# A change to a kernel

A Trainium2 kernel in raw Bass. Each change is traced through the code before it is run; then its result is given, and at the end why.

## The inputs

The reference program's inputs, by name, type and shape:

~~~text
x: float32 [4, 512, 512]
ctx_2048: float32 [4, 64, 512]
mask_BxSxS2_ff0: float32 [4, 512, 64]
g_xattn: float32 [2]
g_ffn: float32 [2]
L0_xattn_wq: float32 [512, 2048]
L0_xattn_wk: float32 [512, 512]
L0_xattn_wv: float32 [512, 512]
L0_xattn_wo: float32 [2048, 512]
L0_xattn_wk_ctx: float32 [512, 512]
L0_xattn_wv_ctx: float32 [512, 512]
L0_xattn_q_norm_w: float32 [128]
L0_xattn_k_norm_w: float32 [128]
L0_ffn_gate_w: float32 [16, 512]
L0_ffn_w_gate: float32 [16, 512, 352]
L0_ffn_w_up: float32 [16, 512, 352]
L0_ffn_w_down: float32 [16, 352, 512]
L0_ffn_sw_gate: float32 [512, 704]
L0_ffn_sw_up: float32 [512, 704]
L0_ffn_sw_down: float32 [704, 512]
L1_xattn_wq: float32 [512, 512]
L1_xattn_bq: float32 [512]
L1_xattn_wk: float32 [512, 512]
L1_xattn_bk: float32 [512]
L1_xattn_wv: float32 [512, 512]
L1_xattn_bv: float32 [512]
L1_xattn_wo: float32 [512, 512]
L1_xattn_bo: float32 [512]
L1_ffn_w1: float32 [2048, 512]
L1_ffn_g1: float32 [512]
L1_ffn_w2: float32 [2048, 512]
L1_ffn_g2: float32 [512]
L1_ffn_w3: float32 [512, 2048]
L1_ffn_g3: float32 [2048]
~~~

## The kernel

This version passes the check below. Parts that the changes do not touch are left out, as marked.

~~~python
from contextlib import ExitStack
import numpy as np
import concourse.bass as bass
from concourse import mybir
F32 = mybir.dt.float32
F32R = mybir.dt.float32r
BF16 = mybir.dt.bfloat16
F16 = mybir.dt.float16
I32 = mybir.dt.int32
ALU = mybir.AluOpType
ACT = mybir.ActivationFunctionType
AX = mybir.AxisListType
P = 128
B = 4
L = 512
D = 512
KD = D // P
NT = B * L // P
BT = L // P
T = 64
HD = 128
KVH = 4
GH = 4
KEYS = T + L
E = 16
TOPK = 4
I = 352
IS = 704
CAP = 256
# ... lines 30 to 42 left out
        self.eng, self.sem, self.before, self.count = eng, sem, 0, 0
    def base(self, before):
        self.before, self.count = before, 0
# ... lines 46 to 50 left out
class Scope:
    def __init__(self, nc, ctx, stage):
        self.nc, self.ctx, self.stage, self.sems = nc, ctx, stage, []
# ... lines 54 to 57 left out
    def sb(self, name, shape, dt=F32):
        return self.ctx.enter_context(self.nc.sbuf_tensor(f"{self.stage}_{name}", shape, dt))
    def ps(self, name, shape, dt=F32):
        return self.ctx.enter_context(self.nc.psum_tensor(f"{self.stage}_{name}", shape, dt))
    def sem(self, name):
        self.sems.append(self.nc.alloc_semaphore(f"{self.stage}_{name}"))
        return self.sems[-1]
def hold(eng):
    eng.nop(nofuse=True)
def mm3(pe, out, lhs_hi, lhs_lo, rhs_hi, rhs_lo, first, last):
    pe.matmul(out, lhs_hi, rhs_lo, start=first, stop=False)
    pe.matmul(out, lhs_lo, rhs_hi, start=False, stop=False)
    return pe.matmul(out, lhs_hi, rhs_hi, start=False, stop=last)
def attention0_stage(nc, x, ident, tri, gates, xT, xh, xl, next_weights, next_loaded, xn_dram, x_in, ctx_in, wq_in, wk_in, wv_in, wo_in, wkc_in, wvc_in, qw_in, kw_in, g_xattn, g_ffn,
# ... lines 72 to 170 left out
    with ExitStack() as ctx:
        s_ = Scope(nc, ctx, "a0")
        raw = s_.sb("raw", [P, KD, 512])
# ... lines 174 to 199 left out
        ssc, msc, src = (s_.sb(n, [P, 2, KVH]) for n in ("ssc", "msc", "src"))
# ... lines 201 to 220 left out
        TR = s_.ps("TR", [P, 2, 512])
# ... lines 222 to 250 left out
        SPLIT = KEYS // 2
        def pair(t, h):
            at = 0 if keys(t) <= 512 else 512 - SPLIT
            return S[:, 2 * (h % 2):2 * (h % 2) + 2].rearrange("p a n -> p (a n)")[:, at:at + keys(t)]
        def tok(t):
# ... lines 256 to 258 left out
        def rows(kt):
            return T if kt == 0 else P
        with nc.Block() as block:
            @block.sync
            def _(sp):
                def load_pair(g, dst, first_in, second_in, sem):
                    for a, src in enumerate((first_in, second_in)):
                        sp.dma_start(dst[:, :, a], src[:, bass.ds(g * HD, HD)].rearrange("(k p) n -> p k n", p=P)).then_inc(sem, 16)
                def load_q(g):
                    sp.dma_start(raw[:], wq_in[:, bass.ds(g * GH * HD, GH * HD)].rearrange("(k p) n -> p k n", p=P)).then_inc(raw_loaded, 16)
                def load_o(g):
                    sp.dma_start(raw[:], wo_in[bass.ds(g * GH * HD, GH * HD), :].rearrange("(k p) n -> p k n", p=P)).then_inc(raw_loaded, 16)
# ... lines 271 to 292 left out
                sp.dma_start(ident[:], consts["ident"]).then_inc(ident_loaded, 16)
# ... lines 294 to 325 left out
                for s in range(SLOTS):
# ... lines 327 to 346 left out
                    for i in range(3):
# ... lines 348 to 352 left out
                        if (s, i) in TERNS:
                            n = TERNS[s, i]
                            sp.wait_ge(piece_used, PIECES + n + 1)
                            store_tern(n)
                            load_piece(PIECES + n + 2)
                    if s == NEXT_WEIGHTS_SLOT:
                        sp.wait_ge(xlo_ready, s + 4)
                        for j, src in enumerate(next_weights):
                            for k in range(KD):
                                sp.dma_start(xT[:, k, L + j * IS:L + (j + 1) * IS], src[k * P:(k + 1) * P]).then_inc(next_loaded[j][k], 16)
                    if s == TOTAL_SLOT:
                        sp.wait_ge(total_ready, 1)
                        sp.dma_start(total_dram, thr[:]).then_inc(total_stored, 16)
                        sp.wait_ge(total_stored, 16)
                        sp.dma_start(pw[:, 0, 0:3 * P], total_dram.rearrange("p j -> (p j)").partition_broadcast(P)).then_inc(total_loaded, 16)
                        sp.wait_ge(mean_ready, 1)
# ... lines 369 to 379 left out
            def _(act):
                act.wait_ge(ident_loaded, 16)
                act.activation(ident_b[:], ident[:], ACT.Copy).then_inc(half_ready, 1)
                def do(name, i, s, m):
                    if name == "z":
                        act.wait_ge(ctx_turned, i + 1)
                        act.activation(ctxT[i], TR[:, TR_USE["Z", i, 0][0]].rearrange("p (k t) -> p k t", k=KD),
                                       ACT.Copy).then_inc(ctx_copied, 1)
                    if name == "r" and s < SLOTS and row(s, 5, i) is not None:
                        t = row(s, 5, i)
                        act.wait_ge(xn_turned, t + 1)
                        act.activation(xT[:, :, tok(t)], TR[:, TR_USE["R", t, 0][0]].rearrange("p (k t) -> p k t", k=KD),
                                       ACT.Copy).then_inc(xT_ready, 1)
                    if name == "u" and (s == BEGIN or s % PERIOD == PERIOD - 3):
                        t = 0 if s == BEGIN else s + 3
                        if live(t, 0):
                            act.wait_ge(wkv_loaded, 32 * (t // PERIOD + 1))
                            until(act, kv_full, tile, t - 1, m)
                            act.activation(wkvh[:], wkv.rearrange("p k a n -> p k (a n)"), ACT.Copy).then_inc(kvh_ready, 1)
# ... lines 399 to 403 left out
                    if name == "h":
                        act.wait_ge(ck_turned, i + 1)
                        act.activation(kcT[:, i], TR[:, TR_USE["H", i, 0][0]].rearrange("p (h n) -> p h n", h=KVH), ACT.Copy).then_inc(ck_copied, 1)
                    if name == "d":
                        act.wait_ge(cv_full, i + 1)
                        act.activation(vc[:, i], A[:, A_USE["G", i, 0][0]], ACT.Copy).then_inc(cv_copied, 1)
# ... lines 410 to 412 left out
                    if name == "L" and s == SLOTS:
                        act.wait_ge(xT_ready, PERIOD + BT)
                        for k in (0, 2):
                            act.activation(xh[:, k:k + 2], xT[:, k:k + 2, 0:L], ACT.Copy).then_inc(xh_ready, 1)
                    if name == "w" and (s == BEGIN or s % PERIOD in (1, PERIOD - 2)):
                        part = 1 if s % PERIOD == 1 else 0
                        t = 0 if s == BEGIN else s + (2, -1)[part]
                        if live(t, 0):
                            until(act, raw_loaded, loads(part), t, m)
                            until(act, (q_full, wo_full)[part], (tile, opened)[part], t - 1, m)
                            for k in range(KD):
                                act.activation(whi[:, part, k], raw[:, k], ACT.Copy).then_inc(whi_ready, 1)
# ... lines 425 to 428 left out
                    if name == "x" and live(s, 3):
# ... lines 430 to 433 left out
                        act.activation(xch[:, t % 2], xT[:, :, tok(t)], ACT.Copy).then_inc(xhi_ready, 1)
# ... lines 435 to 446 left out
                    if name == "g" and live(s, -1):
                        t = s - 1
                        until(act, p_turned, turn(i), t, m)
                        act.activation(pT[0:rows(i), i % 2], TR[0:rows(i), TR_USE["P", t, i][0]], ACT.Copy).then_inc(pT_ready, 1)
                    if name == "o" and live(s, -1):
                        t = s - 1
                        until(act, o_full, tile, t, m)
                        act.activation(oth[:], A[:, A_USE["V", t, 0][0]], ACT.Copy).then_inc(o_hi, 1)
                    if name == "k" and live(s, 1):
                        t = s + 1
                        until(act, k_turned, tile, t, m)
                        act.activation(kT[:, par(t), key_cols(t)], TR[:, TR_USE["K", t, 0][0], 0:P], ACT.Copy).then_inc(kT_ready, 1)
                    if name == "t" and live(s, 1):
                        t = s + 1
                        until(act, q_turned, tile, t, m)
                        act.activation(qT[:, t % 2], TR[:, TR_USE["T", t, 0][0]], ACT.Copy).then_inc(qT_ready, 1)
                    if name == "v" and live(s, 2):
# ... lines 464 to 468 left out
                        act.activation(vf[:, par(t), 1 + t % BT], bank[:, HD:2 * HD], ACT.Copy).then_inc(kv_act, 1)
# ... lines 470 to 478 left out
            def _(ve):
                ve.memset(mhalf[:], -0.5).then_inc(tab_ready, 1)
                ve.memset(heps[:], HD * 1e-6).then_inc(tab_ready, 1)
                def do(name, i, s, m):
# ... lines 483 to 494 left out
                    if name == "X" and row(s, 5, i) is not None:
# ... lines 496 to 502 left out
                        ve.tensor_scalar(xn[:, u], x[:, t % PERIOD], mv[:, u, 0:1], rstd[:, u:u + 1], ALU.subtract, ALU.mult).then_inc(xn_ready, 1)
                    if name == "r":
# ... lines 505 to 507 left out
                        ve.tensor_copy(xT[:, :, tok(t)], S[:, i].rearrange("p (k t) -> p k t", k=KD)).then_inc(xT_ready, 1)
                    if name == "L" and s == SLOTS + 1:
                        for n, k in enumerate((0, 2)):
                            ve.wait_ge(xh_ready, n + 1)
                            ve.tensor_tensor(xl[:, k:k + 2], xT[:, k:k + 2, 0:L], xh[:, k:k + 2].bitcast(F32), ALU.subtract).then_inc(xl_ready, 1)
# ... lines 513 to 516 left out
                    if name == "u":
                        ve.wait_ge(kvh_ready, 1)
                        ve.tensor_tensor(wkvl[:], wkv.rearrange("p k a n -> p k (a n)"), wkvh[:].bitcast(F32), ALU.subtract).then_inc(kvl_ready, 1)
# ... lines 520 to 600 left out
            def _(pool):
                pool.wait_ge(tab_ready, 2)
                def do(name, i, s, m):
# ... lines 604 to 607 left out
                    if name == "w" and (s == BEGIN or s % PERIOD in (1, PERIOD - 2)):
                        part = 1 if s % PERIOD == 1 else 0
                        t = 0 if s == BEGIN else s + (2, -1)[part]
                        if live(t, 0):
                            for k in range(KD):
                                until(pool, whi_ready, chunk(part, k), t, m)
                                pool.tensor_tensor(wlo[:, part, k], raw[:, k], whi[:, part, k].bitcast(F32),
                                                   ALU.subtract).then_inc(wlo_ready, 1)
                    if name == "x" and live(s, 3):
                        t = s + 3
                        until(pool, xhi_ready, tile, t, m)
                        pool.tensor_tensor(xcl[:, t % 2], xT[:, :, tok(t)], xch[:, t % 2].bitcast(F32), ALU.subtract).then_inc(xlo_ready, 1)
# ... lines 620 to 636 left out
                    if name == "u" and s % PERIOD == PERIOD - 3:
                        t = s + 3
                        if live(t, 0):
                            pool.wait_ge(kvh_ready, t // PERIOD + 1)
                            pool.tensor_tensor(wkvl[:], wkv.rearrange("p k a n -> p k (a n)"), wkvh[:].bitcast(F32), ALU.subtract).then_inc(kvl_ready, 1)
                    if name == "c":
# ... lines 643 to 645 left out
                        pool.tensor_tensor(src[:, i], msc[:, i], mhalf[:, 0:KVH], ALU.pow).then_inc(ck_rs, 1)
                        pool.wait_ge(ck_done, i + 1)
                        pool.wait_ge(ck_rs, i + 1)
                        pool.tensor_tensor(kc[:, i], kc[:, i], src[:, i].unsqueeze(2).broadcast_to([P, KVH, HD]), ALU.mult).then_inc(ck_ready, 1)
                walk(pool, POOL_ORDER, do)
            @block.tensor
            def _(pe):
# ... lines 653 to 665 left out
                        sem, count = {"P": (pT_ready, turn(before[2])), "T": (qT_ready, tile), "K": (kT_ready, tile),
                                      "Z": (ctx_copied, tile), "R": (xT_ready, tile), "H": (ck_copied, tile)}[before[0]]
                        until(pe, sem, count, before[1], m)
                    return TR[:, bank]
                def do(name, i, s, m):
# ... lines 671 to 711 left out
                    if name == "S":
# ... lines 713 to 720 left out
                        pieces = [(0, nk)] if nk <= 512 else [(0, SPLIT), (SPLIT, nk)]
# ... lines 722 to 724 left out
                    if name == "W":
# ... lines 726 to 730 left out
                        bank, hq = A[:, A_USE["W", t, 0][0]], slice(i * P, (i + 1) * P)
                        last = mm3(pe, bank, oth[:, hq], otl[:, hq], whi[:, 1, i], wlo[:, 1, i], i == 0, i == GH - 1)
                        if i == GH - 1:
                            last.then_inc(wo_full, 1)
                    if name == "k":
# ... lines 736 to 741 left out
                        for k in (2 * i, 2 * i + 1):
                            last = mm3(pe, bank, xch[:, t % 2, k], xcl[:, t % 2, k], wkvh[:, k], wkvl[:, k], k == 0, k == KD - 1)
                        if i == 1:
                            last.then_inc(kv_full, 1)
                    if name == "q":
# ... lines 747 to 750 left out
                        last = mm3(pe, A[:, A_USE["q", t, 0][0]], xch[:, t % 2, i], xcl[:, t % 2, i], whi[:, 0, i], wlo[:, 0, i],
# ... lines 752 to 754 left out
                    if name == "P":
# ... lines 756 to 761 left out
                        for h in range(GH):
                            last = pe.transpose(bank[:, h * P:(h + 1) * P], pr[t % 2][:, h, c0:c0 + P], ident[:])
                        last.then_inc(p_turned, 1)
                    if name == "V":
# ... lines 766 to 771 left out
                        r, nkt = slice(0, rows(i)), t % BT + 2
# ... lines 773 to 775 left out
                    if name == "K":
                        until(pe, q_ready, tile, t, m)
                        bank = bank_of_TR("K", t, 0, s, m)
                        pe.transpose(bank[:, 0:P], qa[:, t % 2, GH], ident[:]).then_inc(k_turned, 1)
                    if name == "T":
                        until(pe, q_ready, tile, t, m)
                        bank = bank_of_TR("T", t, 0, s, m)
                        for h in range(GH):
                            last = pe.transpose(bank[:, h * P:(h + 1) * P], qa[:, t % 2, h], ident[:])
                        last.then_inc(q_turned, 1)
                walk(pe, PE_ORDER, do)
def ffn0_front_stage(nc, x, ident, tri, gates, xT, xh, xl, w_loaded, gate_in, consts, sd_in, ex_raw, ex_loaded, ex_weights,
                     xn_dram, y_dram, y_stored, ids, slot_weight, xg, gathered):
    IT = [P] * 5 + [IS - 5 * P]
# ... lines 790 to 795 stand in the diff
    ES = E * NS
    PARTS = 5
# ... lines 798 to 805 stand in the diff
        dl = s.sb("dl", [R0, NI, D], F32R)
        midh, midl = (s.sb(q, [P, NI, L], F32R) for q in ("midh", "midl"))
        raw = [xT[:, :, L + z * IS:L + (z + 1) * IS] for z in range(2)]
        sil, mid = (s.sb(q, [P, 2, L]) for q in ("sil", "mid"))
        gw = sil[0:E, 0]
        parts_raw = sil[:, 1, 0:NT * TOPK * PARTS]
# ... lines 812 to 835 left out
        choice = [[xT[:, 2 * u + z, 0:NT * ES * PARTS // 4].bitcast(BF16).rearrange("p (t s v) -> p t s v", t=NT // 2, s=ES)
                   for z in range(2)] for u in range(2)]
        GB = s.ps("GB", [P, 2, 512])
        UB = s.ps("UB", [P, 2, 512])
        DN = s.ps("DN", [P, 2, 512])
        LG = s.ps("LG", [P, 512])
# ... lines 842 to 848 stand in the diff
        x_hi, x_lo, gu_full, silu_done, mid_done, mid_hi, mid_lo, dn_full, x_done = (s.sem(q) for q in (
            "x_hi", "x_lo", "gu_full", "silu_done", "mid_done", "mid_hi", "mid_lo", "dn_full", "x_done"))
        centred, exp_done, mask_ready, rank_ready, rows_ready, found_ready, ids_ready = (s.sem(q) for q in (
            "centred", "exp_done", "mask_ready", "rank_ready", "rows_ready", "found_ready", "ids_ready"))
        flat = lambda t: t[:].rearrange("p t e -> p (t e)")
# ... lines 854 to 860 stand in the diff
                sp.dma_start(gw, gate_in).then_inc(gw_loaded, 16)
                sp.dma_start(numbers[:], consts["numbers"].partition_broadcast(P)).then_inc(r_loaded, 16)
# ... lines 863 to 869 stand in the diff
                def store_norm(i):
                    sp.wait_ge(xn_ready, i - BT + 1)
                    sp.dma_start(xn_dram[i * P:(i + 1) * P, :], ring[:, i % RING]).then_inc(stored[i % RING], 16)
                for i in range(BT, NT):
                    store_norm(i)
                for i in range(NT):
                    if i == NT - BT:
                        sp.wait_ge(gu_full, NI * B)
# ... lines 878 to 895 left out
            def _(pe):
                def turn(i):
                    pe.wait_ge(xn_ready, i - BT + 1)
                    if i >= BT + 2:
                        pe.wait_ge(copied, i - BT - 1)
                    for k in range(KD):
                        last = pe.transpose(DN[:, i % 2, k * P:(k + 1) * P], ring[:, i % RING, k * P:(k + 1) * P], ident[:])
                    last.then_inc(turned, 1)
                def logits(i):
                    if i >= BT:
                        pe.wait_ge(copied, i - BT + 1)
                    for k in range(KD):
# ... lines 908 to 913 stand in the diff
                        pe.wait_ge(x_lo, b)
# ... lines 915 to 925 stand in the diff
                    if n >= 2:
                        pe.wait_ge(x_done, n - 1)
                    tok = slice(i * P, (i + 1) * P)
# ... lines 929 to 939 stand in the diff
                    for t in range(NT - 1):
                        later = NT - 1 - t
                        last = pe.matmul(R[:, (t + 1) * E:NE].rearrange("p (t e) -> p t e", e=E), ones_b[:],
                                         mask_b[:, t:t + 1].broadcast_to([P, later, E]), start=False, stop=later == 1)
                    last.then_inc(rank_ready, 1)
                def collect(j):
                    pe.wait_ge(rows_ready, j + 1)
                    for t in range(NT):
                        last = pe.matmul(R[:, NE:NE + ES * PARTS], at_slot[:, j % 2, t],
# ... lines 949 to 964 stand in the diff
                                turn(i)
                            for i in late(t - 2) if t > 1 else ():
                                logits(i)
                        if b == 2 and t in (2, 4):
                            collect(t // 2 - 1)
# ... lines 970 to 981 stand in the diff
            def _(act):
                def copy(i):
                    act.wait_ge(turned, i - BT + 1)
                    if i == BT:
                        act.wait_ge(w_lo, 2 * KD)
                    act.activation(xT[:, :, i * P:(i + 1) * P], DN[:, i % 2].rearrange("p (k t) -> p k t", k=KD),
                                   ACT.Copy).then_inc(copied, 1)
# ... lines 989 to 998 stand in the diff
                        if b == 0 and t > 0:
# ... lines 1000 to 1018 stand in the diff
                        act.wait_ge(copied, NT - BT)
                        act.wait_ge(centred, 1)
                        act.activation(flat(pm), flat(lg), ACT.Exp).then_inc(exp_done, 1)
# ... lines 1022 to 1024 left out
            def _(ve):
# ... lines 1026 to 1038 left out
                def norm_rows(i):
                    ve.wait_ge(rstd_ready, i - BT + 1)
                    if i >= BT + RING:
                        ve.wait_ge(turned, i - BT - RING + 1)
# ... lines 1043 to 1051 stand in the diff
                    ve.tensor_tensor(dl[q, r], rawd[q, r], dh[q, r].bitcast(F32), ALU.subtract).then_inc(d_lo, 1)
                def split_x(b):
                    ve.wait_ge(x_hi, b)
                    ve.tensor_tensor(xl[:], xT[:, :, b * L:(b + 1) * L], xh[:].bitcast(F32), ALU.subtract).then_inc(x_lo, 1)
# ... lines 1056 to 1064 stand in the diff
                def route_centre():
                    for r in range(RING):
                        ve.wait_ge(stored[r], 16 * (NT - BT) // RING)
                    ve.wait_ge(turned, NT - BT)
# ... lines 1069 to 1072 left out
                    ve.tensor_tensor(lg[:], lg[:], spread(red), ALU.subtract).then_inc(centred, 1)
# ... lines 1074 to 1097 left out
                def route_positions():
                    step(ve.tensor_tensor_scan(flat(pos), ones[:], flat(mask), 0.0, ALU.mult, ALU.add))
                    step(ve.tensor_tensor(pos[:], pos[:], mask[:], ALU.subtract))
                    ve.wait_ge(r_loaded, 48)
                    step(ve.tensor_tensor(pos[:], pos[:], toff.unsqueeze(2).broadcast_to([P, NT, E]), ALU.subtract))
                def route_slots():
                    ve.wait_ge(rank_ready, 1)
                    step(ve.tensor_copy(flat(rank), R[:, 0:NE]))
# ... lines 1106 to 1109 left out
                    step(ve.scalar_tensor_tensor(flat(part), flat(part), NOWHERE, flat(valid), ALU.subtract, ALU.mult))
# ... lines 1111 to 1119 left out
                def route_parts():
                    for v in range(2, PARTS):
                        src = at_weight if v == 2 else rest
                        step(ve.tensor_copy(parts[:, :, :, v], src[:]))
                        if v + 1 < PARTS:
                            step(ve.tensor_tensor(rest[:], src[:], parts[:, :, :, v], ALU.subtract))
                def route_partition(j):
                    if j >= 2:
                        ve.wait_ge(found_ready, j - 1)
                    c.link(ve.tensor_tensor(at_slot[:, j % 2], slots_of.unsqueeze(1).broadcast_to([P, NT, P]),
                                            at_part[:, j].unsqueeze(2).broadcast_to([P, NT, P]), ALU.is_equal))
                def route_rows(j):
                    step(ve.tensor_tensor(at_expert[:], halves_of.unsqueeze(1).broadcast_to([P, NT, ES]),
                                          at_half[:, j].unsqueeze(2).broadcast_to([P, NT, ES]), ALU.is_equal))
                    for z in range(2):
                        ts = slice(z * NT // 2, (z + 1) * NT // 2)
                        c.link(ve.tensor_tensor(choice[j % 2][z], at_expert[:, ts].unsqueeze(3).broadcast_to([P, NT // 2, ES, PARTS]),
                                                parts[:, j, ts].unsqueeze(2).broadcast_to([P, NT // 2, ES, PARTS]), ALU.mult))
                    c.order()
                    ve.sem_inc(rows_ready, 1)
                def route_table():
                    ve.wait_ge(found_ready, TOPK)
                    step(ve.tensor_copy(found[:].rearrange("p s v -> p (s v)"), R[:, NE:NE + ES * PARTS]))
# ... lines 1143 to 1149 left out
                    ve.tensor_copy(ids[:], number[:]).then_inc(ids_ready, 1)
                ve.memset(mhalf[:], -0.5).then_inc(half_ready, 1)
                for j in range(2):
                    for k in range(KD):
# ... lines 1154 to 1159 stand in the diff
                            for i in late(t):
                                norm_sums(i)
                            for i in late(t):
                                norm_rows(i)
                        if (b, t) == (0, 0):
                            ve.wait_ge(r_loaded, 48)
                            ve.wait_ge(gw_turned, 1)
# ... lines 1167 to 1171 left out
                            ve.sem_inc(parts_taken, 1)
# ... lines 1173 to 1182 left out
                            if t == 5:
                                route_positions()
                        if b == 2:
                            if t in (0, 1, 3):
# ... lines 1187 to 1201 stand in the diff
                            route_slots()
                        if b == 1:
                            route_choice(i)
                        if (b, i) == (1, BT - 1):
# ... lines 1206 to 1208 left out
def expert_parts(side):
    gu = KD * I
    return (side[:, 0:gu].rearrange("p (k n) -> p k n", k=KD), side[:, gu:2 * gu].rearrange("p (k n) -> p k n", k=KD),
            side[:, 2 * gu:2 * gu + EXPERT_TILES * D].rearrange("p (k n) -> p k n", k=EXPERT_TILES))
def load_expert(sp, raw, loaded, e, wg_in, wu_in, wd_in):
    g, up, d = expert_parts(raw)
    for dst, src in ((g, wg_in), (up, wu_in)):
        sp.dma_start(dst, src[bass.ds(e, 1)].rearrange("o (k p) n -> p (o k) n", p=P)).then_inc(loaded, 16)
# ... lines 1217 to 1220 left out
def experts_stage(nc, ident, xn_dram, y_dram, y_stored, wg_in, wu_in, wd_in, raw, loaded, ids, slot_weight, xg, gathered, eo, added, load_next,
                  homes, attention, x, mean, at, gates, mask_in, att_loaded, x_loaded):
    IT = [(0, 128), (128, 128), (256, 96)]
    NI = len(IT)
    NS = CAP // P
    GU = KD * I
    FULL = 2 * GU + (NI - 1) * D
    TAIL = IT[-1][1]
    NW = 3
    with ExitStack() as ctx:
        s = Scope(nc, ctx, "e")
        whi, wlo, xgh, xgl, sil, midh, midl = homes["sbuf"]
        TR, GUP, MID, DN = homes["psum"]
        mid = MID[:, :, 0:CAP]
        wT, sq, gsw, mask, kbd, vbd, ctx_raw, bk, bv, bq, gbo, amax, sw, inv, ident_h, scalars = attention
        att_turns = s.ps("att_turns", [P, 2, 512])
        M = s.ps("M", [P, 2, 512])
        TRB = s.ps("TRB", [P, 2, 1024], F16)
        w_raw = x[:].rearrange("p (j o) d -> p j o d", j=4)
        kvT = raw[:, 0, 0:2 * KD * D].rearrange("p (w k n) -> p w k n", w=2, k=KD)
        ones, nbig = raw[:, 0, 2 * KD * D:2 * KD * D + P], raw[:, 0, 2 * KD * D + P:2 * KD * D + P + 1]
        wi = raw[:, 1, 0:2 * KD * D].rearrange("p (w o n) -> p w o n", w=2, o=KD)
# ... lines 1243 to 1250 left out
        *w_loaded, ctx_loaded, bias_loaded = att_loaded
# ... lines 1252 to 1258 left out
        gu_full, silu_done, mid_done, mid_hi, mid_lo = (s.sem(q) for q in ("gu_full", "silu_done", "mid_done", "mid_hi", "mid_lo"))
        dn_full, dn_copied = s.sem("dn_full"), s.sem("dn_copied")
        def pieces(j):
            if j < 2:
                return [(slice(0, P), slice(j * GU, (j + 1) * GU))]
            return [(slice(0, P), slice(2 * GU, FULL)), (slice(0, TAIL), slice(FULL, FULL + D))]
        with nc.Block() as block:
            @block.sync
            def _(sp):
# ... lines 1268 to 1273 left out
                sp.wait_ge(dn_full, NS * E)
# ... lines 1275 to 1278 left out
                for b in range(B):
                    sp.dma_start(x[:, b * BT:(b + 1) * BT, :],
                                 y_dram[b * L:(b + 1) * L].rearrange("(t p) d -> p t d", p=P)).then_inc(x_loaded[b], 16)
                sp.wait_ge(mask_loaded, 16)
            @block.gpsimd
            def _(pool):
# ... lines 1285 to 1291 left out
                def split_lo(e):
                    for j in (1,) if e == 0 else range(2):
                        pool.wait_ge(whi_ready, NW * e + j + 1)
                        pool.wait_ge(gu_lo, 2 * e + j)
                        for q, cs in pieces(j):
                            pool.tensor_tensor(wlo[e % 2][q, cs], raw[q, e % 2, cs], whi[e % 2][q, cs].bitcast(F32),
                                               ALU.subtract).then_inc(gu_lo, 1)
# ... lines 1299 to 1315 left out
                pool.wait_ge(dn_full, NS * (E - 1))
# ... lines 1317 to 1319 left out
                for side in range(2):
                    pool.memset(vbd[side * T:(side + 1) * T, :, :, 2 * D1 + side], 1.0).then_inc(const_ready, 1)
                add(E - 1)
            @block.tensor
            def _(pe):
# ... lines 1325 to 1337 left out
                def att_turn(n):
                    if n == 0:
                        pe.wait_ge(ctx_loaded, 16)
                    if n in (2, 2 + KD):
                        pe.wait_ge(w_loaded[n // (2 + KD)], 16)
# ... lines 1343 to 1347 left out
                def keys(o):
                    if o == 0:
                        for n in (3, 5):
                            wait_copy(n)
                        pe.wait_ge(mid_done, NI * E)
# ... lines 1353 to 1374 left out
                for e in range(E):
                    u = e % 2
                    gh, uh, dh = expert_parts(whi[u])
                    gl, ul, dl = expert_parts(wlo[u])
                    pe.wait_ge(x_lo, e + 1)
                    for t, (i0, rows) in enumerate(IT):
                        n = NI * e + t
                        if n >= 2:
                            pe.wait_ge(mid_done, n - 1)
                        for side, (wh, wl) in enumerate(((gh, gl), (uh, ul))):
                            if t == 0:
                                pe.wait_ge(gu_lo, 2 * e + side + 1)
# ... lines 1387 to 1396 left out
                    for t in range(NS):
                        if e >= 1:
                            pe.wait_ge(dn_copied, NS * (e - 1) + t + 1)
                        for k, (i0, rows) in enumerate(IT):
                            if t == 0:
                                pe.wait_ge(mid_lo, NI * e + k + 1)
                            tok = slice(t * P, (t + 1) * P)
# ... lines 1404 to 1497 left out
            def _(ve):
                def split_x(e):
                    ve.wait_ge(x_hi, e + 1)
                    for t in range(NS):
                        tok = slice(t * P, (t + 1) * P)
# ... lines 1503 to 1534 left out
                def values(t):
# ... lines 1536 to 1538 left out
                    for half in range(2):
                        src = vs[half * T:(half + 1) * T, t].rearrange("p (j s d) -> p j s d", s=2, d=D1)
# ... lines 1541 to 1604 left out
def attention1_ffn1_homes(nc, kept, right, sb):
    def at_right(name, shape, dt=F32):
        return right.enter_context(nc.sbuf_tensor(name, shape, dt, side="right"))
# ... lines 1608 to 1638 left out
def attention1_ffn1_stage(nc, x, x_loaded, ident, gates, wT, sq, bq, gsw, gbo, mask, kbd, vbd, g12, g3, w12T, w3T, at, out, prefetch, homes):
# ... lines 1640 to 1699 left out
    with ExitStack() as ctx:
        s_ = Scope(nc, ctx, "af")
        (cx, xq, xqT, qs, qT, p, pT, o, oq, oqT, y, floor, vbias, stats, mv, var, root, unroot, rec, sx, pm, inv, reco, so) = (homes[n] for n in (
            "cx xq xqT qs qT p pT o oq oqT y floor vbias stats mv var root unroot rec sx pm inv reco so").split())
# ... lines 1704 to 1730 left out
        with nc.Block() as block:
            @block.sync
            def _(sp):
                prefetch(sp, turned)
                out_rows = out.rearrange("b t d -> (b t) d")
# ... lines 1736 to 2138 left out
def build(nc, a, consts, out):
    with ExitStack() as ctx:
        def sb(scope, name, shape, dt=F32):
            return scope.enter_context(nc.sbuf_tensor(name, shape, dt))
        x = sb(ctx, "x_res", [P, NT, D])
        ident = sb(ctx, "ident_f32", [P, P])
        tri = sb(ctx, "tri_f32", [P, P])
        gates = sb(ctx, "gates", [P, 4])
        mean, at = sb(ctx, "mean", [P, 3]), sb(ctx, "at", [P, 3])
# ... lines 2148 to 2153 left out
        RAW, OUT = [P, 2, 2 * KD * I + EXPERT_TILES * D], [P, 2, CAP // P, D]
        with nc.sbuf_tensor("expert_out", OUT, F32, side="right") as eo, nc.sbuf_tensor("expert_raw", RAW, F32, side="right") as raw:
            pass
        rows = ctx.enter_context(ExitStack())
        xT = rows.enter_context(nc.sbuf_tensor("xT", [P, KD, B * L], F32, side="right"))
        xh, xl = (rows.enter_context(nc.sbuf_tensor(q, [P, KD, L], F32R, side="right")) for q in ("xh", "xl"))
# ... lines 2160 to 2169 left out
        with ExitStack() as layer:
# ... lines 2171 to 2192 left out
            bridge.enter_context(nc.sbuf_tensor("expert_out_kept", OUT, F32, side="right"))
            bridge.enter_context(nc.sbuf_tensor("expert_raw_kept", RAW, F32, side="right"))
            with ExitStack() as experts:
                HALVES, TURNED, MIDDLE = [P, 2 * KD * I + EXPERT_TILES * D], [P, 2, KD, CAP], [P, 2, EXPERT_TILES, CAP]
                pairs = [[sb(experts, f"e_w{half}{u}", HALVES, F32R) for half in ("hi", "lo")] for u in range(2)]
                xgh, xgl = (sb(experts, f"e_xg{half}", TURNED, F32R) for half in "hl")
                sil = sb(experts, "e_sil", [P, 2, CAP])
                midh, midl = (sb(experts, f"e_mid{half}", MIDDLE, F32R) for half in "hl")
                psum = [experts.enter_context(nc.psum_tensor(f"e_{q}", shape, F32)) for q, shape in (
# ... lines 2202 to 2214 left out
            w12T = [weights.enter_context(nc.sbuf_tensor(f"w12T{j}", [P, KD, F1], BF16, side="right")) for j in range(2)]
# ... lines 2216 to 2267 left out
~~~

## The check

Each version is built for the chip and then run in the instruction-level simulator with its race detector on. The run must end, and the outputs must be finite and agree with the reference within bounds. A version can fail by a data race, a semaphore race, a deadlock, NaN or inf, wrong values, a read of memory that it has not written, or a refusal by the build. The simulator fills memory that was never written with NaN and refuses most reads of bytes that still belong to an earlier tile.

## Change 1, to the kernel above

~~~diff
--- before.py
+++ after.py
@@ -790,6 +790,9 @@
     AT = [sum(IT[:j]) for j in range(len(IT))]
     NI = len(IT)
     R0 = IT[0]
+    LAST = NI - 1
+    TAIL = IT[LAST]
+    UP = slice(TAIL, 2 * TAIL)
     NE = NT * E
     RING = 4
     NS = CAP // P
@@ -798,8 +801,7 @@
     NOWHERE = 999.0
     with ExitStack() as ctx:
         s = Scope(nc, ctx, "m")
-        gh, gl, uh, ul = (ctx.enter_context(nc.sbuf_tensor(f"m_{q}", [P, KD, IS], F32R, side="right"))
-                          for q in ("gh", "gl", "uh", "ul"))
+        guh, gul = (ctx.enter_context(nc.sbuf_tensor(f"m_{q}", [P, 2, KD, IS], F32R, side="right")) for q in ("guh", "gul"))
         dh = s.sb("dh", [R0, NI, D], F32R)
         with ExitStack() as early:
             rawd = early.enter_context(nc.sbuf_tensor("m_landing", [R0, NI, D], F32))
@@ -842,7 +844,7 @@
         R = s.ps("R", [P, 512])
         d_loaded, gw_loaded, r_loaded = s.sem("d_loaded"), s.sem("gw_loaded"), s.sem("r_loaded")
         w_hi, w_lo, d_hi, d_lo = s.sem("w_hi"), s.sem("w_lo"), s.sem("d_hi"), s.sem("d_lo")
-        parts_taken = s.sem("parts_taken")
+        parts_taken, tail_hi, d_copied, clear_ready = s.sem("parts_taken"), s.sem("tail_hi"), s.sem("d_copied"), s.sem("clear_ready")
         half_ready, dve, var_ready, rstd_ready, xn_ready = (s.sem(q) for q in ("half_ready", "dve", "var_ready", "rstd_ready", "xn_ready"))
         stored = [s.sem(f"stored{r}") for r in range(RING)]
         turned, copied, gw_turned, gw_ready, lg_ready = (s.sem(q) for q in ("turned", "copied", "gw_turned", "gw_ready", "lg_ready"))
@@ -854,7 +856,9 @@
         def late(t):
             return (BT + 2 * t, BT + 2 * t + 1)
         def down_pieces():
-            return [(slice(0, R0), slice(0, 3)), (slice(0, R0), slice(3, NI - 1)), (slice(0, IT[-1]), slice(NI - 1, NI))]
+            return [(slice(0, R0), slice(0, 3)), (slice(0, R0), slice(3, LAST)), (slice(0, TAIL), slice(LAST, NI))]
+        def out_rows(t):
+            return slice(0, IT[t]) if t < LAST else UP
         with nc.Block() as block:
             @block.sync
             def _(sp):
@@ -863,7 +867,8 @@
                 sp.dma_start(spare[:], consts["spare"]).then_inc(r_loaded, 16)
                 sp.dma_start(parts_raw, consts["parts"]).then_inc(r_loaded, 16)
                 sp.dma_start(rawd[:, 0:NI - 1], sd_in[0:AT[-1]].rearrange("(k p) n -> p k n", p=R0)).then_inc(d_loaded, 16)
-                sp.dma_start(rawd[0:IT[-1], NI - 1], sd_in[AT[-1]:IS]).then_inc(d_loaded, 16)
+                for rows in (slice(0, TAIL), UP):
+                    sp.dma_start(rawd[rows, LAST], sd_in[AT[LAST]:IS]).then_inc(d_loaded, 16)
                 for t in range(NS):
                     for rows in (xn_dram, y_dram):
                         sp.dma_start(rows[(NT + t) * P:(NT + t + 1) * P, :], consts["pad"]).then_inc(y_stored, 16)
@@ -908,6 +913,11 @@
                         last = pe.matmul(LG[:, i * E:(i + 1) * E], xT[:, k, i * P:(i + 1) * P], gwT[:, k], start=k == 0, stop=k == KD - 1)
                     if i == NT - 1:
                         last.then_inc(lg_ready, 1)
+                def turn_gates():
+                    pe.wait_ge(gw_loaded, 16)
+                    for k in range(KD):
+                        last = pe.transpose(R[:, k * E:(k + 1) * E], gw[:, k * P:(k + 1) * P], ident[0:E, 0:E])
+                    last.then_inc(gw_turned, 1)
                 def gate_up(b, t):
                     n = NI * b + t
                     if t == 0 and b > 0:
@@ -915,11 +925,17 @@
                     if n >= 2:
                         pe.wait_ge(mid_done, n - 1)
                     cs = slice(AT[t], AT[t] + IT[t])
-                    for j, (bank, wh, wl) in enumerate(((GB, gh, gl), (UB, uh, ul))):
+                    if t == LAST:
                         for k in range(KD):
-                            if n == 0:
-                                pe.wait_ge(w_lo, j * KD + k + 1)
-                            last = mm3(pe, bank[0:IT[t], t % 2], wh[:, k, cs], wl[:, k, cs], xh[:, k], xl[:, k], k == 0, k == KD - 1)
+                            last = mm3(pe, GB[:, t % 2], guh[:, :, k, cs], gul[:, :, k, cs], xh[:, k], xl[:, k], k == 0, k == KD - 1)
+                    else:
+                        for j, bank in enumerate((GB, UB)):
+                            for k in range(KD):
+                                if n == 0:
+                                    pe.wait_ge(w_lo, j * KD + k + 1)
+                                last = mm3(pe, bank[:, t % 2], guh[:, j, k, cs], gul[:, j, k, cs], xh[:, k], xl[:, k], k == 0, k == KD - 1)
+                            if n == 0 and j == 0:
+                                turn_gates()
                     last.then_inc(gu_full, 1)
                 def down(b, i):
                     n = BT * b + i
@@ -929,11 +945,16 @@
                     for k in range(NI):
                         if i == 0:
                             pe.wait_ge(mid_lo, NI * b + k + 1)
+                        if i == 0 and k == LAST:
+                            pe.wait_ge(tail_hi, b + 1)
                         if n == 0 and k == 0:
                             pe.wait_ge(d_lo, len(down_pieces()))
-                        last = mm3(pe, DN[:, i % 2], midh[0:IT[k], k, tok], midl[0:IT[k], k, tok], dh[0:IT[k], k], dl[0:IT[k], k],
-                                   k == 0, k == NI - 1)
-                    last.then_inc(dn_full, 1)
+                            pe.wait_ge(d_copied, 1)
+                            pe.wait_ge(clear_ready, 1)
+                        if k < LAST:
+                            mm3(pe, DN[:, i % 2], midh[:, k, tok], midl[:, k, tok], dh[:, k], dl[:, k], k == 0, False)
+                    pe.matmul(DN[:, i % 2], midl[:, LAST, tok], dl[:, LAST], start=False, stop=False)
+                    pe.matmul(DN[:, i % 2], midh[:, LAST, tok], dl[:, LAST], start=False, stop=True).then_inc(dn_full, 1)
                 def ranks():
                     pe.wait_ge(mask_ready, 1)
                     pe.matmul(R[:, 0:NE], tri_b[:], flat(mask_b), start=True, stop=False)
@@ -949,16 +970,13 @@
                                          choice[j % 2][2 * t // NT][:, t % (NT // 2)].rearrange("p s v -> p (s v)"),
                                          start=j == 0 and t == 0, stop=j == TOPK - 1 and t == NT - 1)
                     last.then_inc(found_ready, 1)
-                pe.wait_ge(gw_loaded, 16)
-                for k in range(KD):
-                    last = pe.transpose(R[:, k * E:(k + 1) * E], gw[:, k * P:(k + 1) * P], ident[0:E, 0:E])
-                last.then_inc(gw_turned, 1)
                 for b in range(B):
                     for t in range(NI):
                         gate_up(b, t)
                         if (b, t) == (0, 0):
                             pe.wait_ge(gw_ready, 1)
-                            for i in range(BT):
+                        if b == 0 and t < 2:
+                            for i in (2 * t, 2 * t + 1):
                                 logits(i)
                         if b == 0:
                             for i in late(t - 1) if t > 0 else ():
@@ -970,12 +988,15 @@
                     if b == 0:
                         for i in late(NI - 1):
                             turn(i)
-                        for i in (*late(NI - 2), *late(NI - 1)):
+                        for i in late(NI - 2):
                             logits(i)
                     if b == 1:
                         ranks()
                     for i in range(BT):
                         down(b, i)
+                        if (b, i) == (0, 0):
+                            for r in late(NI - 1):
+                                logits(r)
                         if b == 2 and i in (0, 2):
                             collect(2 + i // 2)
             @block.scalar
@@ -989,10 +1010,10 @@
                 def split_x(b):
                     act.wait_ge(gu_full, NI * b)
                     act.activation(xh[:], xT[:, :, b * L:(b + 1) * L], ACT.Copy).then_inc(x_hi, 1)
-                for j, hi in enumerate((gh, uh)):
+                for j in range(2):
                     for k in range(KD):
                         act.wait_ge(w_loaded[j][k], 16)
-                        act.activation(hi[:, k], raw[j][:, k], ACT.Copy).then_inc(w_hi, 1)
+                        act.activation(guh[:, j, k], raw[j][:, k], ACT.Copy).then_inc(w_hi, 1)
                 for b in range(B):
                     for t in range(NI):
                         n = NI * b + t
@@ -1000,19 +1021,23 @@
                             for i in late(t - 1):
                                 copy(i)
                         if n == 1:
-                            act.wait_ge(d_loaded, 32)
+                            act.wait_ge(d_loaded, 48)
                             for q, r in down_pieces():
                                 act.activation(dh[q, r], rawd[q, r], ACT.Copy).then_inc(d_hi, 1)
+                            act.activation(dl[UP, LAST], rawd[UP, LAST], ACT.Copy).then_inc(d_copied, 1)
                         act.wait_ge(gu_full, n + 1)
                         if n >= 2:
                             act.wait_ge(mid_done, n - 1)
                         if n == 1:
                             act.wait_ge(parts_taken, 1)
-                        act.activation(sil[0:IT[t], t % 2], GB[0:IT[t], t % 2], ACT.Silu).then_inc(silu_done, 1)
+                        r = out_rows(t)
+                        act.activation(sil[r, t % 2], GB[0:IT[t], t % 2], ACT.Silu).then_inc(silu_done, 1)
                         if t == 0 and b > 0:
                             act.wait_ge(dn_full, BT * b)
                         act.wait_ge(mid_done, n + 1)
-                        act.activation(midh[0:IT[t], t], mid[0:IT[t], t % 2], ACT.Copy).then_inc(mid_hi, 1)
+                        act.activation(midh[r, t], mid[r, t % 2], ACT.Copy).then_inc(mid_hi, 1)
+                        if t == LAST:
+                            act.activation(midh[0:TAIL, t], mid[r, t % 2], ACT.Copy).then_inc(tail_hi, 1)
                     if b == 0:
                         for i in late(NI - 1):
                             copy(i)
@@ -1043,9 +1068,8 @@
                         ve.wait_ge(stored[i % RING], 16 * ((i - BT) // RING))
                     ve.tensor_scalar(ring[:, i % RING], x[:, i], mv[:, i % 2, 0:1], rstd[:, i % 2], ALU.subtract, ALU.mult).then_inc(xn_ready, 1)
                 def split_weight(j, k):
-                    hi, lo = ((gh, gl), (uh, ul))[j]
                     ve.wait_ge(w_hi, KD * j + k + 1)
-                    ve.tensor_tensor(lo[:, k], raw[j][:, k], hi[:, k].bitcast(F32), ALU.subtract).then_inc(w_lo, 1)
+                    ve.tensor_tensor(gul[:, j, k], raw[j][:, k], guh[:, j, k].bitcast(F32), ALU.subtract).then_inc(w_lo, 1)
                 def split_down(n):
                     q, r = down_pieces()[n]
                     ve.wait_ge(d_hi, n + 1)
@@ -1056,9 +1080,10 @@
                 def group(b, t):
                     n = NI * b + t
                     ve.wait_ge(silu_done, n + 1)
-                    ve.tensor_tensor(mid[0:IT[t], t % 2], UB[0:IT[t], t % 2], sil[0:IT[t], t % 2], ALU.mult).then_inc(mid_done, 1)
+                    r, up = out_rows(t), GB if t == LAST else UB
+                    ve.tensor_tensor(mid[r, t % 2], up[r, t % 2], sil[r, t % 2], ALU.mult).then_inc(mid_done, 1)
                     ve.wait_ge(mid_hi, n + 1)
-                    ve.tensor_tensor(midl[0:IT[t], t], mid[0:IT[t], t % 2], midh[0:IT[t], t].bitcast(F32), ALU.subtract).then_inc(mid_lo, 1)
+                    ve.tensor_tensor(midl[r, t], mid[r, t % 2], midh[r, t].bitcast(F32), ALU.subtract).then_inc(mid_lo, 1)
                 def add(n):
                     ve.wait_ge(dn_full, n + 1)
                     ve.scalar_tensor_tensor(x[:, n], DN[:, n % 2], gates[:, 1:2], x[:, n], ALU.mult, ALU.add).then_inc(x_done, 1)
@@ -1154,6 +1179,7 @@
                         split_weight(j, k)
                 ve.wait_ge(gw_turned, 1)
                 ve.tensor_copy(gwT[:], R[:, 0:KD * E].rearrange("p (k e) -> p k e", k=KD)).then_inc(gw_ready, 1)
+                ve.memset(midl[0:TAIL, LAST], 0.0).then_inc(clear_ready, 1)
                 for b in range(B):
                     for t in range(NI):
                         if b == 0:
@@ -1187,15 +1213,15 @@
                                 route_partition((t + 1) // 2)
                             if t in (0, 2, 4):
                                 route_rows(t // 2)
-                            if t == 5:
-                                route_partition(3)
-                                route_rows(3)
                     if b == 0:
                         route_centre()
                     if b + 1 < B:
                         split_x(b + 1)
                     for i in range(BT):
                         add(BT * b + i)
+                        if (b, i) == (2, 0):
+                            route_partition(3)
+                            route_rows(3)
                         if (b, i) == (0, 0):
                             route_probabilities()
                         if (b, i) == (1, 0):
~~~

### Trace

1. Hunks in order.
- Constants: LAST=5, TAIL=64, UP=64:128.
- SBUF: gh/uh become guh, gl/ul become gul, each [128,2,4,704].
- Semaphores: tail_hi, d_copied and clear_ready are added.
- out_rows(t) is added. The tail of `sd_in` is loaded twice, into rawd rows 0:64 and 64:128.
- turn_gates moves into gate_up(0,0), after the GB half; it writes R and reads gw.
- gate_up(LAST) writes gate and up together into GB[:,1].
- down fuses the tail into two matmuls over 128 rows of midl, midh and dl.
- logits(0..3) are spread over t=0,1. logits(14) and logits(15) move behind down(0,0).
- ACT: d_loaded 48, a copy into dl[UP,5], silu, midh and a second midh copy with new rows.
- DVE: split_weight, group, a memset of midl[0:64,5]. route_partition(3) and route_rows(3) move behind add(8).

2. Do the weights fit the new views? The four [4,704] tensors take 4×11264 = 45056 bytes per partition, and two [2,4,704] tensors take the same. `guh[:, j, k]` is written by ACT, and `gul[:, j, k]` by DVE after `w_hi` reaches KD*j+k+1. The PE waits `w_lo` for j*4+k+1 at n=0. At t=5 it already has w_lo 8, so every half is present.

3. gate_up(b,5): `guh[:, :, k, cs]` has cs=640:704, hence 2×64=128 stationary columns. Output rows 0:64 are gate and 64:128 are up, 512 fp32 in one bank. The bank GB[:,1] was last used at t=3, and `pe.wait_ge(mid_done, n - 1)` with n=5 waits for 4, which is group(0,3). The silu of that trip came before it. The reuse is ordered.

4. Tail on ACT and DVE: silu reads GB[0:64,1] and writes sil[64:128,1]. Group multiplies GB[64:128,1] by sil[64:128,1], with only one PSUM input. The start partitions are 0 and 64, and the two DVE inputs share quadrant 2. silu_done orders ACT's read of the bank before the DVE read. midh[64:128,5], then midh[0:64,5], are copied from mid[64:128,1]. The next writer of mid[:,1] is group n=7, which waits silu_done 8, issued on ACT after the n=5 copies; ACT is strict FIFO and also waits mid_done and gu_full in between. tail_hi counts b+1 and mid_lo counts the DVE half.

5. Arithmetic of the fused tail. midl rows are [0 ; lo], midh rows [hi ; hi], dl rows [d_lo ; d_hi]. The first matmul gives lo·d_hi. The second gives hi·d_lo + hi·d_hi. The three products of mm3 are all there, and the group closes with `stop=True`. Who writes the zero rows? `ve.memset(midl[0:TAIL, LAST], 0.0)`, with clear_ready waited at n=0. group(b,5) writes only rows 64:128, so the zeros last through the printed code. Whether an omitted view covers those bytes cannot be seen.

6. dl is created after `early` closes, so it can lie on rawd's bytes. Is the copy `dl[UP, LAST]` from `rawd[UP, LAST]` harmful? It is the same range in place. split_down(2) touches rows 0:64 only, and the dh copies read rows 0:64 for the tail. d_loaded has three DMAs, 3×16=48, and the wait is 48. It stands whether or not the tensors alias.

7. turn_gates: gw is sil[0:16,0]. ACT's first write of sil[:,0] waits gu_full 1, incremented by a matmul issued after the transposes; the Trainium skill's TensorE page says matmuls complete in program order. Could there be a cycle? PE's j=0 needs w_lo 4 and j=1 needs 8. DVE issues all eight before `ve.wait_ge(gw_turned, 1)`. There is no cycle. gw_ready still precedes logits(0).

8. Moved logits. late(t) = (4+2t, 5+2t), so late(4) = 12,13 and late(5) = 14,15. At b=0 after the loop the PE runs turn(14), turn(15), logits(12), logits(13), then down(0,0), then logits(14), logits(15). Before, logits(14) and logits(15) stood ahead of down(0,0), and they carry `pe.wait_ge(copied, i - BT + 1)`: 11 and 12. Did anything depend on these waits?

9. DN is shared. turn(14) writes DN[:,0], and turn(15) writes DN[:,1]. ACT's copy(14) reads `DN[:, i % 2]` = DN[:,0] and is the 11th copied increment. down(0,0) writes DN[:,0] with start on k=0. Its waits: `if n >= 2` is false at n=0; then mid_lo 1, d_lo 3, d_copied 1, clear_ready 1. The last copied value the PE has seen is 10, from logits(13) and from turn(15) (15-4-1=10). Nothing waits for 11.

10. Could another wait imply copy(14)? mid_lo 1 comes from group(0,0), far earlier. d_hi and d_copied come from ACT's n=1 trip, and d_lo from DVE's split_down. mid_lo 2..6 are set inside the t loop, and tail_hi 1 is incremented by ACT at t=5. ACT issues `for i in late(NI - 1): copy(i)` only after that loop, so after tail_hi. Every wait in down(0,0) is met by events ahead of copy(14). The read by ACT and the write by PE of DN[:,0] are unordered, in the same bank and quadrants.

11. How wide is the window? Of the mid_lo counts the first k=0 matmul needs only 1, while ACT must still finish silu, midh and the tail copy of t=5 before copy(14). So the PE will likely write the bank well before copy(14) reads it. xT columns of row tile 14 would then take partial down sums, and copy(14) can also overlap the k=5 matmuls released by tail_hi. The PSUM page of the Trainium skill says such a pair on one bank and quadrant is not arbitrated.

12. down(0,1) against copy(15): logits(15) now stands between and waits copied 12, so bank 1 is ordered. Only down(0,0) is exposed.

13. Is there a deadlock through lg_ready? It comes after down(0,0). DVE's splits and group(0,5) precede route_centre, so down(0,0) can finish without route_centre. ACT's copy(14) and copy(15) need only turned. No cycle appears.

14. b=2: route_partition(3) follows add(8) and waits found_ready 2, given by collect(1) at t=4. PE's collect(3) sits after down(2,2), which needs x_done 9, i.e. add(8). Rows_ready 4 then follows without needing a later PE step. choice[1] was last read by collect(1), covered by found_ready 2.

15. Weighing: the fused tail, its zero rows and duplicated rows hold. The fault is the lost `copied` 11 wait ahead of down(0,0), a missing order on DN[:,0] present on every schedule. A race detector should report it before any output is compared; the wrong xT tile 14 is the second consequence. The forecast is a data race between PE's down(0,0) and ACT's copy(14).

Verdict before the run: it fails with a data race (chance of passing: 4 in 100).

### Result

The version was refused by the build.

~~~text
AssertionError: matmul: the stationary operand (lhsT) lowers to [[5632, 128], [2816, 2], [1, 64]], which must be a [K, M] pattern with exactly one free dimension (got 3 dims including the partition dim); slice or rearrange lhsT so its free dims merge (the compiler back end: "RHS AP can only have one free dimension")
  line 900, in ffn0_front_stage: @block.tensor
  line 975, in _: gate_up(b, t)
  line 930, in gate_up: last = mm3(pe, GB[:, t % 2], guh[:, :, k, cs], gul[:, :, k, cs], xh[:, k], xl[:, k], k == 0, k == KD - 1)
  line 68, in mm3: pe.matmul(out, lhs_hi, rhs_lo, start=first, stop=False)
~~~

## Trying a fix

The message prints lhsT as [[5632, 128], [2816, 2], [1, 64]]: 128 partitions, then two free dims. A row of guh holds 2×4×704 = 5632 elements, and gate and up of one k lie 4×704 = 2816 apart, so the two 64-column tails cannot merge. The change's `guh[:, :, k, cs]`, and gul likewise, set this off. A repair can make the tails adjacent for each k. Storing the up tail directly after the gate tail, ahead of up's main columns, needs no extra bytes and keeps the fused tail. That piece gets its own ninth w_hi and w_lo count, also before `copy(BT)` overwrites raw. Separately, steps 9 and 10 hold: moving logits(14) removed the `copied` 11 wait between copy(14)'s read and down(0,0)'s write of DN[:,0]; it is restored.

~~~diff
--- before.py
+++ after.py
@@ -794,4 +794,7 @@
     TAIL = IT[LAST]
     UP = slice(TAIL, 2 * TAIL)
+    WIDTH = (IS, AT[LAST])
+    COLS = (slice(0, IS), slice(IS + TAIL, 2 * IS))
+    TAILS = slice(AT[LAST], IS + TAIL)
     NE = NT * E
     RING = 4
@@ -802,5 +805,5 @@
     with ExitStack() as ctx:
         s = Scope(nc, ctx, "m")
-        guh, gul = (ctx.enter_context(nc.sbuf_tensor(f"m_{q}", [P, 2, KD, IS], F32R, side="right")) for q in ("guh", "gul"))
+        guh, gul = (ctx.enter_context(nc.sbuf_tensor(f"m_{q}", [P, KD, 2 * IS], F32R, side="right")) for q in ("guh", "gul"))
         dh = s.sb("dh", [R0, NI, D], F32R)
         with ExitStack() as early:
@@ -925,14 +928,16 @@
                     if n >= 2:
                         pe.wait_ge(mid_done, n - 1)
-                    cs = slice(AT[t], AT[t] + IT[t])
                     if t == LAST:
+                        if b == 0:
+                            pe.wait_ge(w_lo, 2 * KD + 1)
                         for k in range(KD):
-                            last = mm3(pe, GB[:, t % 2], guh[:, :, k, cs], gul[:, :, k, cs], xh[:, k], xl[:, k], k == 0, k == KD - 1)
+                            last = mm3(pe, GB[:, t % 2], guh[:, k, TAILS], gul[:, k, TAILS], xh[:, k], xl[:, k], k == 0, k == KD - 1)
                     else:
                         for j, bank in enumerate((GB, UB)):
+                            cs = slice(COLS[j].start + AT[t], COLS[j].start + AT[t] + IT[t])
                             for k in range(KD):
                                 if n == 0:
                                     pe.wait_ge(w_lo, j * KD + k + 1)
-                                last = mm3(pe, bank[:, t % 2], guh[:, j, k, cs], gul[:, j, k, cs], xh[:, k], xl[:, k], k == 0, k == KD - 1)
+                                last = mm3(pe, bank[:, t % 2], guh[:, k, cs], gul[:, k, cs], xh[:, k], xl[:, k], k == 0, k == KD - 1)
                             if n == 0 and j == 0:
                                 turn_gates()
@@ -991,4 +996,5 @@
                         for i in late(NI - 2):
                             logits(i)
+                        pe.wait_ge(copied, NT - BT - 1)
                     if b == 1:
                         ranks()
@@ -1005,5 +1011,5 @@
                     act.wait_ge(turned, i - BT + 1)
                     if i == BT:
-                        act.wait_ge(w_lo, 2 * KD)
+                        act.wait_ge(w_lo, 2 * KD + 1)
                     act.activation(xT[:, :, i * P:(i + 1) * P], DN[:, i % 2].rearrange("p (k t) -> p k t", k=KD),
                                    ACT.Copy).then_inc(copied, 1)
@@ -1014,5 +1020,6 @@
                     for k in range(KD):
                         act.wait_ge(w_loaded[j][k], 16)
-                        act.activation(guh[:, j, k], raw[j][:, k], ACT.Copy).then_inc(w_hi, 1)
+                        act.activation(guh[:, k, COLS[j]], raw[j][:, k, 0:WIDTH[j]], ACT.Copy).then_inc(w_hi, 1)
+                act.activation(guh[:, :, IS:IS + TAIL], raw[1][:, :, AT[LAST]:IS], ACT.Copy).then_inc(w_hi, 1)
                 for b in range(B):
                     for t in range(NI):
@@ -1070,5 +1077,5 @@
                 def split_weight(j, k):
                     ve.wait_ge(w_hi, KD * j + k + 1)
-                    ve.tensor_tensor(gul[:, j, k], raw[j][:, k], guh[:, j, k].bitcast(F32), ALU.subtract).then_inc(w_lo, 1)
+                    ve.tensor_tensor(gul[:, k, COLS[j]], raw[j][:, k, 0:WIDTH[j]], guh[:, k, COLS[j]].bitcast(F32), ALU.subtract).then_inc(w_lo, 1)
                 def split_down(n):
                     q, r = down_pieces()[n]
@@ -1178,4 +1185,6 @@
                     for k in range(KD):
                         split_weight(j, k)
+                ve.wait_ge(w_hi, 2 * KD + 1)
+                ve.tensor_tensor(gul[:, :, IS:IS + TAIL], raw[1][:, :, AT[LAST]:IS], guh[:, :, IS:IS + TAIL].bitcast(F32), ALU.subtract).then_inc(w_lo, 1)
                 ve.wait_ge(gw_turned, 1)
                 ve.tensor_copy(gwT[:], R[:, 0:KD * E].rearrange("p (k e) -> p k e", k=KD)).then_inc(gw_ready, 1)
~~~

Columns 640:768 of each k now form one free dim of 128, gate tail then up tail, and the totals stay at 1408 columns per k. DVE makes w_lo 9 before it waits for gw_turned, so no cycle arises. The `copied` 11 wait rests on ACT work that does not need down(0,0). What remains is a left-out user of the weights or counts, or a build rule on the F32R memset that the first refusal hid. A pass is likelier than not. Chance of passing: 77 in 100.

The patched version was refused by the build.

~~~text
AssertionError: memset: ap has dtype dt.float32r, which MEMSET cannot write (the compiler back end fails NEFF generation with NCC_IXCG864, an ISA check); memset a float32 bitcast of the access pattern instead, ap.bitcast(dt.float32), which fills it with the constant's float32 bits (a float32r matmul truncates the low 12 mantissa bits of whatever the tile holds)
  line 2299, in kernel: build(nc, aps, consts, out)
  line 2213, in build: ffn0_front_stage(nc, x, ident, tri, gates, xT, xh, xl, shared_loaded, a["L0_ffn_gate_w"], consts, a["L0_ffn_sw_down"], raw, loaded, weights, xn_dram, y_dram, y_stored, ids, slot_weight, xg, gathered)
  line 1056, in ffn0_front_stage: @block.vector
  line 1191, in _: ve.memset(midl[0:TAIL, LAST], 0.0).then_inc(clear_ready, 1)
~~~

### A second try, on top of the first

The first fault is gone: the refusal now comes from the vector block, after the tensor block with both fused tail matmuls was built, so another fault that the first one hid now shows. The run does not reach the simulator, so it says nothing yet of the restored `copied` wait. The message says that MEMSET cannot write dt.float32r. midl is created as F32R, and the change added `ve.memset(midl[0:TAIL, LAST], 0.0)` to give the fused tail its zero rows 0:64. The repair here keeps those rows and the clear_ready order, but names the destination as F32. The zero bits are the same, and float32r truncation leaves them zero. The other printed memsets, mhalf, heps and vbd among them, are not the ones refused; the change adds no other memset.

~~~diff
--- before.py
+++ after.py
@@ -1189,5 +1189,5 @@
                 ve.wait_ge(gw_turned, 1)
                 ve.tensor_copy(gwT[:], R[:, 0:KD * E].rearrange("p (k e) -> p k e", k=KD)).then_inc(gw_ready, 1)
-                ve.memset(midl[0:TAIL, LAST], 0.0).then_inc(clear_ready, 1)
+                ve.memset(midl[0:TAIL, LAST].bitcast(F32), 0.0).then_inc(clear_ready, 1)
                 for b in range(B):
                     for t in range(NI):
~~~

The bitcast covers the same 64 rows and 512 columns, with the same number of elements, so the zeros and the clear_ready count stay as they were, and the element type is one that MEMSET writes. No wait or buffer changes. The run should now reach the simulator, where the rotated weights, the moved routing steps and the left-out lines are met for the first time; a race hidden there is the main risk. Chance of passing: 82 in 100.

The patched version passed the check.

The run confirms the build's acceptance of both layouts and a clean simulation; the patched version was not run on a chip. The patch cures both refusals and keeps the fused tail. It gives up the one-piece up weights: ACT and DVE each gain a tail instruction, which comes after all eight chunks. The `copied` 11 wait closes a race that the printed code shows, but no run tested it alone; it could also stand inside `down`.

## Why change 1 failed

The deciding rule, that `lhsT` takes exactly one free dimension, comes from the first message. Before the change, `gh` and `uh` were separate tensors, sliced at one `k`, so each operand met it. The second rule, from the second message, is that MEMSET cannot write float32r. The kernel before the change had no zero rows in `midl`: each tail product read only the rows `0:IT[k]`.

On a chip. The build refuses this version, so no program exists and nothing reaches a chip.

The trace in hindsight. Step 3 went wrong. It reckoned "2×64=128 stationary columns", counting elements but not dims, and so assumed that any 128 columns can be a stationary operand. Step 2 computed the shape's bytes but not its strides. Step 5 quoted the memset that supplies the zero rows and asked whether they last, but not whether the instruction may write the tile's dtype.

The race of steps 9 to 11 is sound by the printed code, but it is not what the check met first, since the build stopped before any simulation. No version without the `copied` 11 wait reached the simulator, and the patched version has the wait. Step 15 ranked this race first, although a build refusal comes before any race report. Its statement that the fused tail holds fails for the gate and up operand and for the way the zero rows are written; the arithmetic of the down products does hold.

To carry over. When a change fuses two weight slices into one stationary operand by slicing an extra axis, write out its [step, count] list and check that the free dims merge into one. Check too that each added instruction may write its tile's dtype. Do this before weighing any race, because the build checks it first.
